# A change to a kernel

A Trainium2 kernel in raw Bass. Each change is traced through the code before it is run; then its result is given, and at the end why.

## The inputs

From the reference program:

~~~python
kernel_name = 'mk_vit_tower_cls_d1_tok_img768_r4_720362'
~~~

The reference program's inputs, by name, type and shape:

~~~text
x: float32 [16, 3, 96, 96]
cls_tok: float32 [1, 1, 192]
L0_tok_W_emb: float32 [768, 192]
L0_tok_b_emb: float32 [192]
L0_tok_pos_embedding: float32 [1, 37, 192]
L0_tok_cls_token: float32 [1, 1, 192]
L0_attn_qkv_w: float32 [576, 192]
L0_attn_out_w: float32 [192, 192]
L0_attn_anchor_q: float32 [1, 12, 192]
L0_attn_w_local: float32 []
L0_attn_w_stride: float32 []
L0_attn_w_global: float32 []
L0_ffn_Wg: float32 [192, 8]
L0_ffn_W1: float32 [8, 192, 768]
L0_ffn_b1: float32 [8, 768]
L0_ffn_W2: float32 [8, 768, 192]
L0_ffn_b2: float32 [8, 192]
~~~

## The kernel

This version passes the check below. Parts that the changes do not touch are left out, as marked.

~~~python
from contextlib import ExitStack
import numpy as np
import concourse.bass as bass
from concourse import mybir
F32 = mybir.dt.float32
F32R = mybir.dt.float32r
I32 = mybir.dt.int32
U32 = mybir.dt.uint32
ALU = mybir.AluOpType
ACT = mybir.ActivationFunctionType
AX = mybir.AxisListType
IMAGES = 16
CH, SIDE, PATCH = 3, 96, 16
GRID = SIDE // PATCH
D = 192
SEQ = GRID * GRID + 2
TOK = IMAGES * SEQ
PER = 3
GTOK = PER * SEQ
GROUPS = -(-IMAGES // PER)
HALF = D // 2
HEADS, HD = 12, 16
HH = HEADS // 2
ANCH = 12
HA = HH * ANCH
TW = 2 * HD
PAIRS = HALF // TW
KV = 2 * PER * TW
WIN, STRIDE = 12, 3
KS = 4
KCH = CH * PATCH * PATCH // 128
E, DF = 8, 768
FCH = DF // 128
TOP = 2
SLOTS = 128
REGION = -(-TOK // SLOTS)
EXTRA = (TOP * TOK - 1) // SLOTS
TILES = E + EXTRA
EMPTY = E * REGION
PASS = DF // 2
AHEAD = 4
WARM = 30
HEAD = 128
TAIL = D - HEAD
WIDE = D + TAIL
ROW = WIDE + 2
DIRECT = GROUPS - 3
REPEATS = ((0, 1, 2), (3, 4, 5), (6, 7))
BIAS_LO = 96
END = BIAS_LO + 1
NS = 6
NY = 3
SPREAD = 2
BLOCKS = -(-TOK // 128)
SPREAD_BANKS = (0, 1, 2, 3, 7)
EPS_LN = 1e-5
EPS_DEN = 1e-6
ROWS = IMAGES * GRID
def group(g):
    n = min(PER, IMAGES - PER * g)
    return g * GTOK, n * SEQ, n
CONSTS = {
# ... lines 63 to 80 left out
OFF = {}
# ... lines 82 to 85 left out
LOADED = _at
CONST_COLS = _at + TOK
def constants():
    c = np.zeros((128, CONST_COLS), np.float32)
    def put(name, a):
        p, n = CONSTS[name]
        c[:p, OFF[name]:OFF[name] + n] = a.reshape(p, n)
# ... lines 93 to 121 left out
def build(nc, x, cls_tok, w_emb, b_emb, pos_emb, cls0, qkv_w, out_w, anchor_q, w_loc, w_str, w_glo,
          wg, w1, b1, w2, b2, consts, out):
    sent = nc.dram_tensor("sent", (EMPTY + 1, SLOTS, ROW), F32).ap()
    sums = nc.dram_tensor("sums", (TOK + SLOTS, D), F32).ap()
    halves = nc.dram_tensor("halves", (2, E, DF), F32).ap()
    with ExitStack() as ctx:
        def pool(stack):
            def sb(name, shape, dt=F32):
                return stack.enter_context(nc.sbuf_tensor(name, shape, dt))
            return sb
        def sem(name):
            return ctx.enter_context(nc.semaphore(name))
        psum = ctx.enter_context(nc.psum_tensor("ps", [128, 8, 512], F32))
        ps = [psum[:, i, :] for i in range(8)]
# ... lines 136 to 145 left out
        row = sb("row", [GTOK, GROUPS, TOP, ROW])
# ... lines 147 to 157 left out
        topi = sb("topi", [GTOK, GROUPS, E], U32)
        sel = sb("sel", [GTOK, GROUPS, TOP, E])
        both = sb("both", [GTOK, GROUPS, E])
        run = sb("run", [GTOK, GROUPS + 1, E])
        pick = sb("pick", [GTOK, TOP, E])
        index = sb("index", [GTOK, GROUPS, TOP], U32)
        share = sb("share", [GTOK, GROUPS, 2])
        part = sb("part", [GTOK, E])
# ... lines 166 to 228 left out
        tab = sb("tab", [1, 2, EXTRA], I32)
        xs = sb("xs", [SLOTS, NS, ROW])
        xhi = sb("xhi", [128, 2, 2, SLOTS], F32R)
        xlo = sb("xlo", [128, 2, SLOTS], F32R)
        xend = sb("xend", [END, 2, SLOTS], F32R)
        hid = sb("hid", [SLOTS, DF])
        hidT = sb("hidT", [128, FCH, SLOTS])
        ys = sb("ys", [SLOTS, NY, D])
        token = sb("token", [SLOTS, TOK])
        which = sb("which", [SLOTS, SPREAD])
        hot = sb("hot", [SLOTS, SPREAD, TOK])
        before_last = h
        final = first
        def const(name):
            p, n = CONSTS[name]
            return cst[:p, OFF[name]:OFF[name] + n]
# ... lines 245 to 252 left out
        before = const("before")
        ident_in = sem("ident_in")
        consts_in = sem("consts_in")
        x_in = [sem(f"x_in{c}") for c in range(CH)]
        wemb_in = sem("wemb_in")
        qkvw_in = sem("qkvw_in")
        outw_in = sem("outw_in")
        pos_in = sem("pos_in")
        anc_in = sem("anc_in")
        wv_in = sem("wv_in")
        wg_in = sem("wg_in")
        w1_in = sem("w1_in")
        b1_in = sem("b1_in")
        bias_out = sem("bias_out")
        bias_in = sem("bias_in")
        dup_in = [sem(f"dup_in{i}") for i in range(len(REPEATS))]
        w2_in = sem("w2_in")
        w2_late = sem("w2_late")
        sent_blank = sem("sent_blank")
        sent_in = sem("sent_in")
        sums_in = sem("sums_in")
        token_in = sem("token_in")
        last_in = sem("last_in")
        added = sem("added")
        xs_in = [sem(f"xs_in{i}") for i in range(NS)]
        out_done = sem("out_done")
        pe_patch_turned = sem("pe_patch_turned")
        pe_base = sem("pe_base")
        pe_weights_turned = sem("pe_weights_turned")
        pe_embedded = sem("pe_embedded")
        pe_xhat_turned = sem("pe_xhat_turned")
        pe_qk = sem("pe_qk")
        pe_v = sem("pe_v")
        pe_key_sums = sem("pe_key_sums")
        pe_keys_turned = sem("pe_keys_turned")
        pe_queries_turned = sem("pe_queries_turned")
        pe_on_anchors = sem("pe_on_anchors")
        pe_keys_values = sem("pe_keys_values")
        pe_scores = sem("pe_scores")
# ... lines 292 to 299 left out
        pe_out_bias = sem("pe_out_bias")
# ... lines 301 to 332 left out
        dv_first = sem("dv_first")
        dv_w1_low = sem("dv_w1_low")
        dv_x_low = sem("dv_x_low")
        dv_hidden = sem("dv_hidden")
        dv_hidden_turned = sem("dv_hidden_turned")
# ... lines 338 to 381 left out
        def patches_of(wh, k):
            return xT[:, k, :].rearrange("p (b s) -> p b s", s=SEQ)[:, :, 2:SEQ].rearrange(
                "p b (i w) -> p w i b", w=GRID)[:, 3 * wh:3 * wh + 3]
        def patch_rows(c, wh):
            return xr[:, 3 * wh:3 * wh + 3, c * PATCH:(c + 1) * PATCH, :]
        def image_rows(c, wh):
            return ximg[:, c, :, 3 * PATCH * wh:3 * PATCH * (wh + 1)].rearrange("p y (w x) -> p w y x", x=PATCH)
        def load_rows(engine, c, i):
            engine.dma_start(ximg[i * IMAGES:(i + 1) * IMAGES, c].rearrange("p y w -> p (y w)"),
                             x.rearrange("b c (i y) w -> c i b (y w)", y=PATCH)[c, i]).then_inc(x_in[c], 16)
        def turned(u):
            return ps[u % 4][:, 0:3 * ROWS].rearrange("p (w i b) -> p w i b", w=3, b=IMAGES)
        def xhat_bank(g):
            return ps[7] if g >= 4 else ps[g % 2]
        def halves_of(bank, n):
            return bank.rearrange("p (i t) -> p i t", i=2)[:, :, 0:n]
        w1lo = w1s[:].bitcast(F32R)
        def patches_over(engine):
            engine.wait_ge(pe_patch_turned, 2 * KCH)
        def turning_over(engine):
            engine.wait_ge(pe_weights_turned, 6)
            engine.wait_ge(pe_base, 1)
        def embedding_over(engine):
            engine.wait_ge(pe_embedded, GROUPS)
        def store_block(engine, b):
            n = min(128, TOK - 128 * b)
            engine.wait_ge(dv_final, b + 1)
            engine.dma_start(out.rearrange("b s d -> (b s) d")[128 * b:128 * b + n, :], final[0:n, b, :]).then_inc(out_done, 16)
        def attention_over(engine):
            engine.wait_ge(pe_heads, GROUPS)
        @block.sync
        def _(sp):
# ... lines 414 to 437 left out
            sp.dma_start(sent.rearrange("r p c -> p r c"),
                         blank[:].unsqueeze(1).broadcast_to([SLOTS, EMPTY + 1, ROW])).then_inc(sent_blank, 16)
            sp.dma_start(sums[TOK:], blank[:, 0:D]).then_inc(sums_in, 16)
            def load_w2(e):
                sp.dma_start(w2s[:, e], w2[e].rearrange("(k p) c -> p k c", p=128)).then_inc(w2_in if e < AHEAD else w2_late, 16)
            for e in range(AHEAD):
                load_w2(e)
            sp.wait_ge(gp_bias_split, 2)
            sp.wait_ge(b1_in, 32)
            sp.dma_start(halves[0], b1hi[:].bitcast(F32)).then_inc(bias_out, 16)
            sp.dma_start(halves[1], b1lo[:].bitcast(F32)).then_inc(bias_out, 16)
            sp.wait_ge(bias_out, 32)
            sp.dma_start(w1s[TAIL:TAIL + 1, :, 1, :], halves[0:1]).then_inc(bias_in, 16)
            sp.dma_start(w1s[BIAS_LO:END, :, 1, :], halves[1:2]).then_inc(bias_in, 16)
            attention_over(sp)
            sp.dma_start(token[:], consts[:, LOADED:]).then_inc(token_in, 16)
            def repeat_high(e):
                sp.wait_ge(ac_w1_high, e + 1)
                batch = [e in b for b in REPEATS].index(True)
                sp.dma_start(w1hi[TAIL:128, e, 1, :].bitcast(F32), w1hi[0:TAIL, e, 1, :].bitcast(F32)).then_inc(dup_in[batch], 16)
            for e in REPEATS[0]:
                repeat_high(e)
            sp.wait_ge(sent_in, 16 * TOP * GROUPS)
            def load_tile(j):
                if j < E:
                    source = sent[j * REGION]
                else:
                    place_of = sp.value_load(tab[0:1, 1, j - E:j - E + 1], min_val=0, max_val=EMPTY)
                    source = sent[bass.ds(place_of, 1)].rearrange("r p c -> (r p) c")
                sp.dma_start(xs[:, j % NS, :], source).then_inc(xs_in[j % NS], 16)
            for j in range(3):
                load_tile(j)
            for e in REPEATS[1]:
                repeat_high(e)
            for j in range(3, NS):
                load_tile(j)
            for e in range(AHEAD, E):
                load_w2(e)
            for g in range(GROUPS):
                t0, n, _ = group(g)
                sp.wait_ge(dv_first, g + 1)
# ... lines 479 to 494 left out
        def _(pe):
            def hold_clock(bank, count):
                for _ in range(count):
                    pe.matmul(bank[:, 0:128], ones[:, 0:128], ones[:, 0:128], start=True, stop=True)
            pe.wait_ge(dv_one, 1)
            hold_clock(ps[4], WARM)
            pe.wait_ge(ident_in, 16)
            def turn_patches(k):
                for wh in range(2):
                    u = 2 * k + wh
                    if wh:
                        pe.wait_ge(ac_patch_rows, k // 2 + 1)
                    else:
                        pe.wait_ge(dv_patch_rows, k // 2 + 1)
                    if u >= 4:
                        pe.wait_ge(ac_patches if wh else dv_patches, k - 1)
                    for w in range(3):
                        last = pe.transpose(ps[u % 4][:, w * ROWS:(w + 1) * ROWS],
# ... lines 513 to 515 left out
            def embed_part(g, k):
                t0, n, _ = group(g)
                ins = pe.matmul(ps[6 + g % 2][0:n, 0:D], xT[:, k, t0:t0 + n], wemb[:, k, :],
                                start=(k == 0), stop=(k == KCH - 1))
                if k == KCH - 1:
                    ins.then_inc(pe_embedded, 1)
            def first_parts(k):
                if k == 0:
                    pe.wait_ge(wemb_in, 16)
                    pe.wait_ge(dv_class_zero, 1)
                pe.wait_ge(dv_patches, k + 1)
                pe.wait_ge(ac_patches, k + 1)
                for g in range(2):
                    embed_part(g, k)
            for k in range(KCH):
                turn_patches(k)
                if k == 1:
                    hold_clock(ps[4], 10)
                if k >= 2:
                    first_parts(k - 2)
                if k == 3:
                    hold_clock(ps[4], 4)
            first_parts(KCH - 2)
            pe.wait_ge(consts_in, 16)
# ... lines 540 to 544 left out
            def turn_projections():
                pe.wait_ge(qkvw_in, 16)
                for i in range(2):
                    for r3 in range(2):
                        if i == 1 and r3 == 1:
                            pe.wait_ge(ac_base, 1)
                        for r in range(3):
                            last = pe.transpose(ps[2 + 2 * i + r3][0:HALF, r * HALF:(r + 1) * HALF],
                                                qkvw[:, 3 * r3 + r, i * HALF:(i + 1) * HALF], ident[0:HALF, 0:HALF])
                        last.then_inc(pe_weights_turned, 1)
# ... lines 555 to 570 left out
            def embed(g):
                pe.wait_ge(dv_embedded, g - 1)
                for k in range(KCH):
                    embed_part(g, k)
            def xhat_turn(g):
                t0, n, _ = group(g)
                pe.wait_ge(ac_xhat, g + 1)
                if g >= 4:
                    pe.wait_ge(dv_embedded, GROUPS)
                    pe.wait_ge(ac_xhat_turned, g)
                elif g >= 2:
                    pe.wait_ge(ac_xhat_turned, g - 1)
                for i in range(2):
                    last = pe.transpose(xhat_bank(g)[0:HALF, i * GTOK:i * GTOK + n],
                                        xn[0:n, g, i * HALF:(i + 1) * HALF], ident[0:n, 0:n])
                last.then_inc(pe_xhat_turned, 1)
# ... lines 587 to 611 left out
            def project_out(g):
                t0, n, _ = group(g)
                pe.wait_ge(ac_heads, g + 1)
                pe.wait_ge(ac_from_anchors, min(g + 2, GROUPS))
                for i in range(2):
                    last = pe.matmul(ps[0][0:n, 0:D], oT[:, g % 2, i, 0:n], woT[:, i, :], start=(i == 0), stop=(i == 1))
                last.then_inc(pe_projected, 1)
# ... lines 619 to 644 left out
            def key_sums(g):
                t0, n, _ = group(g)
                pe.wait_ge(dv_features, g + 1)
                if g >= 1:
                    pe.wait_ge(dv_key_sums, g)
                else:
                    pe.wait_ge(ac_weights, 6)
                if g >= 3:
                    pe.wait_ge(dv_windows, 2 * (g - 2))
                pe.matmul(ps[4][0:n, 0:D], band[:, 0:n], ktok[:, g % KS, :], start=True, stop=True)
                pe.matmul(ps[4][0:n, D:2 * D], strided[0:n, 0:n], ktok[0:n, g % KS, :], start=True, stop=True).then_inc(pe_key_sums, 1)
            def turn_keys(g):
                t0, n, imgs = group(g)
                pe.wait_ge(ac_v, g + 1)
                for i in range(2):
                    keys = ktok[0:n, g % KS, i * HALF:(i + 1) * HALF]
                    c = i * (GTOK + PER)
                    pe.transpose(ps[3][0:HALF, c:c + n], keys, ident[0:n, 0:n])
                    last = pe.matmul(ps[3][0:HALF, c + n:c + n + imgs], keys, vmask[0:n, PER:PER + imgs], start=True, stop=True)
                last.then_inc(pe_keys_turned, 1)
# ... lines 665 to 701 left out
            def keys_values(g):
                n = group(g)[1]
                pe.wait_ge(gp_masked_values, 2 * (g + 1))
                if g >= 1:
                    pe.wait_ge(dv_windows, 2 * g)
                for i in range(2):
                    for r in range(PAIRS):
                        c = i * HALF + r * TW
                        last = pe.matmul(ps[5][TW * r:TW * (r + 1), i * KV:(i + 1) * KV], ktok[0:n, g % KS, c:c + TW],
                                         vm[0:n, g % 2, i, r].rearrange("p k c -> p (k c)"), start=True, stop=True)
                last.then_inc(pe_keys_values, 1)
# ... lines 713 to 730 left out
            def from_anchors(g):
                t0, n, _ = group(g)
                pe.wait_ge(dv_anchored, g + 1)
                for i in range(2):
                    last = pe.matmul(ps[0][0:HALF, i * GTOK:i * GTOK + n], aqT[:, i].rearrange("p h d -> p (h d)"),
                                     qas[:, g % 2, i, 0:n], start=True, stop=True)
                last.then_inc(pe_from_anchors, 1)
            def x2_turn(g):
                t0, n, _ = group(g)
                pe.wait_ge(ac_x2, g + 1)
                pe.wait_ge(ac_global_queries, min(g + 4, GROUPS))
                if g >= 1:
                    pe.wait_ge(dv_logits, g)
                for i in range(2):
                    last = pe.transpose(ps[1][0:HALF, i * GTOK:i * GTOK + n],
                                        row[0:n, g, 0, i * HALF:(i + 1) * HALF], ident[0:n, 0:n])
                last.then_inc(pe_x2_turned, 1)
            def logits(g):
                t0, n, _ = group(g)
                pe.wait_ge(ac_x2_turned, g + 1)
                for i in range(2):
                    last = pe.matmul(ps[1][0:n, 256:256 + E], x2T[:, g % 2, i, 0:n], wgs[:, i, :],
                                     start=(i == 0), stop=(i == 1))
                last.then_inc(pe_logits, 1)
            def places(g):
                t0, n, _ = group(g)
                pe.wait_ge(dv_both, 2 * g + 1)
                pe.wait_ge(dv_windows, 2 * min(g + 4, GROUPS))
                if g >= 1:
                    pe.wait_ge(dv_places, g)
                pe.matmul(ps[4][0:n, 0:E], before[0:n, 0:n], both[0:n, g, :], start=True, stop=False)
                pe.matmul(ps[4][0:n, 0:E], ones[0:GTOK, 0:n], run[:, g, :], start=False, stop=True).then_inc(pe_places, 1)
            def turn_combine(gs):
                pe.wait_ge(dv_combine, gs[-1] + 1)
                if gs[0] == 0:
                    pe.wait_ge(dv_windows, 2 * GROUPS)
                else:
                    pe.wait_ge(ac_combine_turned, 1)
                for g in gs:
                    n = group(g)[1]
                    last = pe.transpose(ps[5][0:E, (g - gs[0]) * GTOK:(g - gs[0]) * GTOK + n], comb[0:n, g, :], ident[0:n, 0:n])
                last.then_inc(pe_combine_turned, 1)
            def output_biases(gs):
                pe.wait_ge(ac_combine_turned, 1 if gs[0] == 0 else 2)
                if gs[0] == 0:
                    pe.wait_ge(dv_windows, 2 * GROUPS)
                    pe.wait_ge(ac_heads, GROUPS)
                else:
                    pe.wait_ge(dv_places, GROUPS)
                for g in gs:
                    t0, n, _ = group(g)
                    pe.matmul(ps[(6, 7, 4)[g // 2]][0:n, (g % 2) * 256:(g % 2) * 256 + D], cT[:, t0:t0 + n], b2s[:],
                              start=True, stop=True).then_inc(pe_out_bias, 1)
            for t in range(GROUPS + 5):
                if t == 3:
                    pe.wait_ge(wg_in, 32)
                if GROUPS < t <= GROUPS + 2:
                    hold_clock(ps[3], 2)
                if 0 <= t - 3 < GROUPS:
                    through_anchors(t - 3)
                    keys_values(t - 3)
                if t == 2:
                    hold_clock(ps[5], 4)
                if 0 <= t - 1 < GROUPS:
                    key_sums(t - 1)
# ... lines 796 to 798 left out
                if t == GROUPS + 2:
                    pe.wait_ge(ac_keys_turned, GROUPS)
                    hold_clock(ps[3], 4)
                if 0 <= t - 4 < GROUPS:
                    outputs(t - 4, 0)
                if t == GROUPS + 1:
                    hold_clock(ps[3], 2)
                if t == 3:
                    pe.wait_ge(ac_keys_turned, 3)
                    hold_clock(ps[3], 4)
                if 0 <= t - 3 < GROUPS:
                    scores(t - 3, 0)
# ... lines 811 to 818 left out
                if GROUPS <= t < GROUPS + 3:
                    hold_clock(ps[3], 2)
                if t == GROUPS + 3:
                    hold_clock(ps[3], 4)
                    pe.wait_ge(dv_h2, GROUPS - 1)
                    project_out(GROUPS - 1)
# ... lines 825 to 830 left out
                if t == GROUPS + 2:
                    hold_clock(ps[3], 4)
                if t == 3:
                    hold_clock(ps[3], 6)
                if 0 <= t - 3 < GROUPS:
                    scores(t - 3, 1)
                if 0 <= t - 5 < GROUPS:
                    logits(t - 5)
                if GROUPS <= t < GROUPS + 3:
                    hold_clock(ps[3], 2)
                if 0 <= t - 6 < GROUPS - 3:
                    places(t - 6)
                if 0 <= t - 4 < GROUPS - 1:
                    project_out(t - 4)
                if t == GROUPS + 3:
                    hold_clock(ps[3], 5)
                    places(GROUPS - 2)
                    turn_combine(range(4))
                if 1 <= t < GROUPS - 3:
                    embed(t + 3)
                if t < GROUPS:
                    project_qkv(t)
                if t == 0:
                    turn_anchors()
                    xhat_turn(1)
                    embed(2)
                    embed(3)
            hold_clock(ps[3], 5)
            places(GROUPS - 1)
            pe.wait_ge(dv_both, 2 * GROUPS)
            pe.matmul(ps[0][0:1, 0:E], ones[0:GTOK, 0:1], run[:, GROUPS, :], start=True, stop=True).then_inc(pe_counts, 1)
            hold_clock(ps[3], 2)
            output_biases(range(4))
            hold_clock(ps[3], 2)
            turn_combine(range(4, GROUPS))
            hold_clock(ps[3], 10)
            output_biases(range(4, GROUPS))
            hold_clock(ps[3], 6)
            def turn_tokens(j):
                pe.wait_ge(xs_in[j % NS], 16 * (j // NS + 1))
                if j >= 2:
                    pe.wait_ge(dv_x_low, j - 1)
                pe.transpose(ps[j % 2][:, 0:SLOTS], xs[:, j % NS, 0:HEAD], ident)
                pe.transpose(ps[j % 2][:, SLOTS:2 * SLOTS],
                             xs[:, j % NS, HEAD:WIDE],
                             ident).then_inc(pe_tile_turned, 1)
            def of_expert(weights, expert):
                return weights[:, bass.ds(expert, 1)].rearrange("p e f -> p (e f)")
            def hidden(j, expert):
                pe.wait_ge(ac_x_high, j + 1)
                pe.wait_ge(dv_x_low, j + 1)
                for c in range(2):
                    if j >= 1:
                        pe.wait_ge(dv_hidden if c else ac_hidden, j)
                    cols = slice(c * PASS, (c + 1) * PASS)
                    products = ((xhi[:, j % 2, 0, :], w1hi[:, :, 0, cols]),
                                (xlo[:, j % 2, :], w1hi[:, :, 0, cols]),
                                (xhi[:, j % 2, 0, :], w1lo[:, :, 0, cols]),
                                (xhi[:, j % 2, 1, :], w1hi[:, :, 1, cols]),
                                (xend[:, j % 2, :], w1lo[0:END, :, 1, cols]))
                    for n, (xx, ww) in enumerate(products):
                        last = pe.matmul(ps[2 + c][:, 0:PASS], xx, of_expert(ww, expert),
                                         start=(n == 0), stop=(n == len(products) - 1))
                    last.then_inc(pe_hidden, 1)
            def turn_hidden(j):
                if j >= 1:
                    pe.wait_ge(ac_hidden_turned, j)
                    pe.wait_ge(dv_hidden_turned, j)
                for c in range(2):
                    pe.wait_ge(dv_hidden if c else ac_hidden, j + 1)
                    for k in range(3):
                        last = pe.transpose(ps[4 + c][:, k * 128:(k + 1) * 128],
                                            hid[:, (3 * c + k) * 128:(3 * c + k + 1) * 128], ident)
                    last.then_inc(pe_hidden_turned, 1)
            def answers(j, expert):
                if j >= 2:
                    pe.wait_ge(ac_answers, j - 1)
                pe.wait_ge(ac_hidden_turned, j + 1)
                pe.wait_ge(dv_hidden_turned, j + 1)
                for k in range(FCH):
                    last = pe.matmul(ps[6 + j % 2][:, 0:D], hidT[:, k, :],
                                     of_expert(w2s[:, :, k, :], expert),
                                     start=(k == 0), stop=(k == FCH - 1))
                last.then_inc(pe_answers, 1)
            def spread(j):
                s = j - (TILES - SPREAD)
                pe.wait_ge(ac_answers, j + 1)
                pe.wait_ge(dv_hot, s + 1)
                for b, bank in enumerate(SPREAD_BANKS):
                    n = min(128, TOK - 128 * b)
                    ins = pe.matmul(ps[bank][0:n, 0:D], hot[:, s, 128 * b:128 * b + n], ys[:, j % NY, :],
                                    start=(s == 0), stop=(s == SPREAD - 1))
                    if s == SPREAD - 1:
                        ins.then_inc(pe_spread, 1)
            pe.wait_ge(dv_count, 1)
            turn_tokens(0)
            turn_tokens(1)
            pe.wait_ge(gp_own, 1)
            pe.wait_ge(bias_in, 32)
            experts = {}
            for j in range(TILES + 1):
                if j < E:
                    pe.wait_ge(ac_w1_high, j + 1)
                    pe.wait_ge(dv_w1_low, j + 1)
                    for batch, repeated in enumerate(REPEATS):
                        if j == repeated[0]:
                            pe.wait_ge(dup_in[batch], 16 * len(repeated))
                    experts[j] = pe.value_load(own[0:1, j:j + 1], min_val=0, max_val=E - 1)
                elif j < TILES:
                    if j == E:
                        pe.wait_ge(dv_tab, 1)
                    experts[j] = pe.value_load(tab[0:1, 0, j - E:j - E + 1], min_val=0, max_val=E - 1)
                if j < TILES:
                    hidden(j, experts[j])
                if j == 1:
                    pe.wait_ge(w2_in, 16 * AHEAD)
# ... lines 947 to 960 left out
        def _(ve):
            links = [0]
            def link(ins):
                links[0] += 1
                ins.then_inc(dv, 1)
                ve.wait_ge(dv, links[0])
# ... lines 967 to 974 left out
            def anchor_features():
                ve.wait_ge(anc_in, 32)
                ve.tensor_scalar(anc[1][:], anc[0][:], 0.0, None, ALU.min).then_inc(dv_anchors, 1)
                ve.wait_ge(ac_anchor_exp, 1)
                ve.scalar_tensor_tensor(anc[3][:], anc[0][:], 0.0, anc[2][:], ALU.max, ALU.add).then_inc(dv_anchors, 1)
# ... lines 980 to 987 left out
            def blend_from_largest():
                ve.wait_ge(wv_in, 48)
                link(ve.tensor_reduce(wv[:, 3:4], wv[:, 0:3], AX.X, ALU.max))
                ve.tensor_scalar(wvn[:, 0:3], wv[:, 0:3], wv[:, 3:4], None, ALU.subtract).then_inc(dv_band_diff, 1)
            def blend():
                ve.wait_ge(ac_band_exp, 1)
                link(ve.tensor_reduce(wv[:, 3:4], wv[:, 0:3], AX.X, ALU.add))
                link(ve.reciprocal(wvn[:, 3:4], wv[:, 3:4]))
                link(ve.tensor_scalar(wvn[:, 0:3], wv[:, 0:3], wvn[:, 3:4], None, ALU.mult))
            def blend_masks():
                ve.tensor_scalar(bandw[:], band[0:GTOK, :], wvn[:, 0:1], None, ALU.mult)
                for kind in range(2):
                    link(ve.tensor_scalar(pairw[:, kind * PER:(kind + 1) * PER, :],
                                          const("pair").unsqueeze(1).broadcast_to([HALF, PER, TW]),
                                          wvn[0:HALF, kind + 1:kind + 2], None, ALU.mult))
            def moments(g, n, src):
                link(ve.bn_stats(stats[0:n, g, :], src))
                ve.bn_aggr(mv[0:n, g, :], stats[0:n, g, :]).then_inc(dv_moments, 1)
            ve.wait_ge(ac_base, 1)
            def embedded(g):
                n = group(g)[1]
                ve.wait_ge(pe_embedded, g + 1)
                ve.tensor_tensor(h[0:n, g, :], ps[6 + g % 2][0:n, 0:D], hbase[0:n, :], ALU.add).then_inc(dv_embedded, 1)
                ve.wait_ge(dv_embedded, g + 1)
                moments(g, n, h[0:n, g, :])
# ... lines 1013 to 1015 left out
            def features(g):
                t0, n, _ = group(g)
                src = ps[2][0:n, 0:2 * D]
                ve.wait_ge(pe_qk, g + 1)
                ve.wait_ge(ac_exp, g + 1)
                if g >= KS:
                    ve.wait_ge(pe_keys_values, g - KS + 1)
                ve.scalar_tensor_tensor(qktok[0:n, g % KS, :], src, 1.0, qkexp[0:n, :], ALU.max, ALU.min).then_inc(dv_features, 1)
            def scaled_queries(g):
# ... lines 1025 to 1032 left out
                link(ve.tensor_reduce(den[0:n], prod[0:n].rearrange("p a (h d) -> p a h d", d=HD), AX.X, ALU.add))
                link(ve.tensor_scalar(den[0:n], den[0:n], EPS_DEN, None, ALU.max))
                link(ve.reciprocal(den[0:n], den[0:n]))
                if g >= 2:
# ... lines 1037 to 1040 left out
            def over_anchors(g):
                t0, n, imgs = group(g)
                r = reca[:, g % 2, :, 0:imgs]
                ve.wait_ge(pe_on_anchors, g + 1)
                link(ve.tensor_scalar(r, ps[0][0:HA, 256:256 + 2 * PER].rearrange("p (i b) -> p i b", i=2)[:, :, 0:imgs],
                                      EPS_DEN, None, ALU.max))
                link(ve.reciprocal(r, r))
                if g >= 2:
                    ve.wait_ge(pe_from_anchors, g - 1)
                ve.tensor_tensor(qas[:, g % 2, :, 0:n].rearrange("p i (b s) -> p i b s", s=SEQ),
                                 halves_of(ps[0][0:HA, 0:2 * GTOK], n).rearrange("p i (b s) -> p i b s", s=SEQ),
                                 r.unsqueeze(3).broadcast_to([HA, 2, imgs, SEQ]), ALU.mult).then_inc(dv_anchored, 1)
            def own_blocks(g):
                if g >= 2:
                    ve.wait_ge(pe_heads, g - 1)
                ve.wait_ge(pe_keys_values, g + 1)
                ve.tensor_tensor(kvb[:, g % 2].rearrange("p i k c -> p i (k c)"),
                                 ps[5][0:HALF, 0:2 * KV].rearrange("p (i c) -> p i c", i=2),
                                 pairw[:].rearrange("p k c -> p (k c)").unsqueeze(1).broadcast_to([HALF, 2, KV]),
                                 ALU.mult).then_inc(dv_keys_values, 1)
            def windows(g, i):
                t0, n, _ = group(g)
                ve.wait_ge(pe_scores, 2 * g + i + 1)
                ve.tensor_tensor(at[0:n, g % 2, HH * i:HH * (i + 1), 0:n].rearrange("p (r a) s -> p r a s", a=2),
                                 psum[0:n, 4:7, 0:2 * n].rearrange("p r (a s) -> p r a s", a=2),
                                 bandw[0:n, 0:n].unsqueeze(1).unsqueeze(1).broadcast_to([n, PAIRS, 2, n]),
                                 ALU.mult).then_inc(dv_windows, 1)
            def residual(g):
                t0, n, _ = group(g)
                ve.wait_ge(pe_projected, g + 1)
                ve.tensor_tensor(h[0:n, g, :], ps[0][0:n, 0:D], h[0:n, g, :], ALU.add).then_inc(dv_h2, 1)
                ve.wait_ge(dv_h2, g + 1)
                moments(g, n, h[0:n, g, :])
            def take_logits(g):
                n = group(g)[1]
                ve.wait_ge(pe_logits, g + 1)
                ve.tensor_copy(logit[0:n, g, :], ps[1][0:n, 256:256 + E]).then_inc(dv_logits, 1)
                ve.wait_ge(dv_logits, g + 1)
            def take_places(g):
                n = group(g)[1]
                ve.wait_ge(pe_places, g + 1)
                ve.tensor_copy(slot[0:n, g, :], ps[4][0:n, 0:E]).then_inc(dv_places, 1)
                ve.wait_ge(dv_places, g + 1)
# ... lines 1084 to 1099 left out
            def route_kept(g):
                route(g, logit[0:group(g)[1], g, :])
            def route_direct(g):
                ve.wait_ge(pe_logits, g + 1)
                route(g, ps[1][0:group(g)[1], 256:256 + E])
            def shares(g):
                n = group(g)[1]
                ve.wait_ge(ac_weight_exp, g + 1)
                link(ve.tensor_scalar(share[0:n, g, 1:2], share[0:n, g, 0:1], 1.0, None, ALU.add))
                link(ve.reciprocal(row[0:n, g, 0, WIDE:WIDE + 1], share[0:n, g, 1:2]))
                ve.wait_ge(gp_row, g + 1)
                link(ve.tensor_tensor(row[0:n, g, 1, WIDE:WIDE + 1], row[0:n, g, 0, WIDE:WIDE + 1], share[0:n, g, 0:1], ALU.mult))
            def send(g, placed):
                n = group(g)[1]
                choose = ve.tensor_tensor(pick[0:n], sel[0:n, g], placed.unsqueeze(1).broadcast_to([n, TOP, E]), ALU.mult)
                if g >= DIRECT:
                    choose.then_inc(dv_places, 1)
                    ve.wait_ge(dv_places, g + 1)
                else:
                    link(choose)
                with nc.allow_low_precision(reason="row numbers: whole, one term of each sum is not zero"):
                    ve.tensor_reduce(index[0:n, g, :], pick[0:n], AX.X, ALU.add).then_inc(dv_row, 1)
            def send_kept(g):
                send(g, slot[0:group(g)[1], g, :])
            def send_direct(g):
                ve.wait_ge(pe_places, g + 1)
                send(g, ps[4][0:group(g)[1], 0:E])
            def combine(g):
                n = group(g)[1]
                link(ve.tensor_scalar(part[0:n], sel[0:n, g, 0, :], row[0:n, g, 0, WIDE:WIDE + 1], None, ALU.mult))
                ve.scalar_tensor_tensor(comb[0:n, g, :], sel[0:n, g, 1, :], row[0:n, g, 1, WIDE:WIDE + 1], part[0:n],
                                        ALU.mult, ALU.add).then_inc(dv_combine, 1)
                ve.wait_ge(dv_combine, g + 1)
# ... lines 1133 to 1194 left out
            attention_over(ve)
            link(ve.tensor_scalar(xend[TAIL:BIAS_LO], ones[TAIL:BIAS_LO, 0:2].unsqueeze(2).broadcast_to([BIAS_LO - TAIL, 2, SLOTS]),
                                  0.0, None, ALU.mult))
            for r in (TAIL, BIAS_LO):
                link(ve.tensor_copy(xend[r:r + 1], ones[r:r + 1, 0:2].unsqueeze(2).broadcast_to([1, 2, SLOTS])))
            def weights_low(e):
                ve.wait_ge(ac_w1_high, e + 1)
                ve.tensor_tensor(w1lo[:, e, 0], w1s[:, e, 0], w1hi[:, e, 0].bitcast(F32), ALU.subtract)
                ve.tensor_tensor(w1lo[0:TAIL, e, 1], w1s[0:TAIL, e, 1], w1hi[0:TAIL, e, 1].bitcast(F32),
                                 ALU.subtract).then_inc(dv_w1_low, 1)
            ve.wait_ge(pe_counts, 1)
            ve.tensor_copy(counts[:], ps[0][0:1, 0:E]).then_inc(dv_count, 1)
# ... lines 1207 to 1212 left out
            link(ve.tensor_reduce(count, full[:], AX.X, ALU.add))
            link(ve.tensor_tensor(ge[:, 0, 0:E, :], count.unsqueeze(1).broadcast_to([1, E, E]),
                                  tri[0:1].rearrange("p (a b) -> p a b", a=E), ALU.mult))
            link(ve.tensor_reduce(start, ge[:, 0, 0:E, :], AX.X, ALU.add))
            link(ve.tensor_tensor(end, start, count, ALU.add))
            link(ve.tensor_scalar(rest, count, -1.0, float(REGION), ALU.mult, ALU.add))
            number = const("tile").rearrange("p (j e) -> p j e", e=E)
            link(ve.tensor_tensor(ge[:, 0], number, end.unsqueeze(1).broadcast_to([1, EXTRA, E]), ALU.is_ge))
            link(ve.tensor_tensor(ge[:, 1], ge[:, 0], rest.unsqueeze(1).broadcast_to([1, EXTRA, E]), ALU.mult))
            link(ve.tensor_reduce(tabf[:], ge[:], AX.X, ALU.add))
            link(ve.tensor_tensor(tabf[:, 1, :], tabf[:, 1, :], number[:, :, 0], ALU.add))
            link(ve.tensor_scalar(tabf[:, 0, :], tabf[:, 0, :], float(E - 1), None, ALU.min))
            link(ve.tensor_scalar(tabf[:, 1, :], tabf[:, 1, :], 1.0, float(EMPTY), ALU.add, ALU.min))
            ve.tensor_copy(tab[:], tabf[:]).then_inc(dv_tab, 1)
            def tokens_low(j):
                ve.wait_ge(ac_x_high, j + 1)
                if j >= 2:
                    ve.wait_ge(pe_hidden, 2 * (j - 1))
                ve.tensor_tensor(xlo[:, j % 2, :], ps[j % 2][:, 0:SLOTS], xhi[:, j % 2, 0].bitcast(F32), ALU.subtract)
                ve.tensor_tensor(xhi[TAIL:128, j % 2, 1, :], ps[j % 2][TAIL:128, SLOTS:2 * SLOTS],
                                 xhi[TAIL:128, j % 2, 1].bitcast(F32), ALU.subtract).then_inc(dv_x_low, 1)
            def one_hot(j):
                s = j - (TILES - SPREAD)
                if s == 0:
                    ve.wait_ge(token_in, 16)
                ve.wait_ge(pe_tile_turned, j + 1)
                link(ve.tensor_copy(which[:, s:s + 1], xs[:, j % NS, WIDE + 1:].bitcast(U32)))
                ve.tensor_scalar(hot[:, s, :], token[:], which[:, s:s + 1], None, ALU.is_equal).then_inc(dv_hot, 1)
            tokens_low(0)
            tokens_low(1)
            for g in range(GROUPS):
                t0, n, _ = group(g)
                ve.wait_ge(pe_out_bias, 2 * (g // 2) + 2)
                ve.tensor_tensor(first[0:n, g, :], ps[(6, 7, 4)[g // 2]][0:n, (g % 2) * 256:(g % 2) * 256 + D],
                                 h[0:n, g, :], ALU.add).then_inc(dv_first, 1)
            for j in range(TILES):
                ve.wait_ge(pe_hidden, 2 * j + 2)
                if j >= 1:
                    ve.wait_ge(pe_hidden_turned, 2 * j)
                ve.tensor_scalar(hid[:, PASS:DF], ps[3][:, 0:PASS], 0.0, None, ALU.max).then_inc(dv_hidden, 1)
                if j + 2 < TILES:
                    tokens_low(j + 2)
# ... lines 1255 to 1268 left out
        def _(ac):
# ... lines 1270 to 1289 left out
            def root(g, layer):
# ... lines 1291 to 1300 left out
                ac.wait_ge(ac_shift, u)
                dst, done = (xn[0:n, g, :], ac_xhat) if layer == 0 else (row[0:n, g, 0, 0:D], ac_x2)
                ac.activation(dst, h[0:n, g, :], ACT.Identity, scale=rstd[0:n, g:g + 1], bias=shift[0:n, g, 1:2]).then_inc(done, 1)
            def xhat_out(g):
                t0, n, _ = group(g)
                ac.wait_ge(pe_xhat_turned, g + 1)
                ac.activation(xhT[0:HALF, :, t0:t0 + n],
                              xhat_bank(g)[0:HALF, 0:2 * GTOK].rearrange("p (i t) -> p i t", i=2)[:, :, 0:n],
                              ACT.Copy).then_inc(ac_xhat_turned, 1)
            def weights_out(m):
                i, r3 = m // 2, m % 2
                ac.wait_ge(pe_weights_turned, m + 1)
                ac.activation(wT[0:HALF, i, 288 * r3:288 * (r3 + 1)], ps[2 + m][0:HALF, 0:288], ACT.Copy).then_inc(ac_weights, 1)
# ... lines 1314 to 1322 left out
            def anchors_out():
                ac.wait_ge(pe_weights_turned, 5)
                ac.activation(woT[:].rearrange("p i c -> p (i c)"), ps[4][0:HALF, 0:2 * D], ACT.Copy).then_inc(ac_weights, 1)
                ac.wait_ge(pe_weights_turned, 6)
                ac.activation(aqs[:], ps[5][0:GTOK, 160:160 + D], ACT.Copy).then_inc(ac_anchor_sum, 1)
                ac.activation(aq[:].rearrange("p i c -> p (i c)"), ps[5][0:HALF, 0:2 * HA], ACT.Copy).then_inc(ac_weights, 1)
            def heads_out(g):
                t0, n, _ = group(g)
                ac.wait_ge(pe_heads, g + 1)
                if g >= 2:
                    ac.wait_ge(pe_projected, g - 1)
                ac.activation(oT[:, g % 2, :, 0:n],
                              ps[7][0:HALF, 0:2 * GTOK].rearrange("p (i t) -> p i t", i=2)[:, :, 0:n], ACT.Copy).then_inc(ac_heads, 1)
# ... lines 1336 to 1352 left out
            def weight(g):
                t0, n, _ = group(g)
                ac.wait_ge(dv_top, g + 1)
                ac.activation(share[0:n, g, 0:1], top[0:n, g, 0:1], ACT.Exp, bias=top[0:n, g, 1:2],
                              scale=-1.0).then_inc(ac_weight_exp, 1)
            def x2_out(g):
                t0, n, _ = group(g)
                ac.wait_ge(pe_x2_turned, g + 1)
                if g >= 2:
                    ac.wait_ge(pe_logits, g - 1)
                ac.activation(x2T[:, g % 2, :, 0:n],
                              ps[1][0:HALF, 0:2 * GTOK].rearrange("p (i t) -> p i t", i=2)[:, :, 0:n],
                              ACT.Copy).then_inc(ac_x2_turned, 1)
            patches_over(ac)
            def combine_out(c):
                lo, hi = 4 * c * GTOK, (4 * GTOK, TOK)[c]
                ac.wait_ge(pe_combine_turned, c + 1)
                ac.activation(cT[:, lo:hi], ps[5][0:E, 0:hi - lo], ACT.Copy).then_inc(ac_combine_turned, 1)
            def weights_high(e):
                ac.activation(w1hi[:, e, 0], w1s[:, e, 0], ACT.Copy)
                ac.activation(w1hi[0:TAIL, e, 1], w1s[0:TAIL, e, 1], ACT.Copy).then_inc(ac_w1_high, 1)
# ... lines 1374 to 1435 left out
            def tokens_high(j):
                ac.wait_ge(pe_tile_turned, j + 1)
                if j >= 2:
                    ac.wait_ge(pe_hidden, 2 * (j - 1))
                ac.activation(xhi[:, j % 2], ps[j % 2][:, 0:2 * SLOTS].rearrange("p (i t) -> p i t", i=2), ACT.Copy)
                ac.activation(xend[0:TAIL, j % 2, :], ps[j % 2][0:TAIL, SLOTS:2 * SLOTS], ACT.Copy).then_inc(ac_x_high, 1)
            def weigh(j):
                ac.wait_ge(pe_answers, j + 1)
                if j >= NY:
                    ac.wait_ge(added, 16 * (j - NY + 1))
                ac.activation(ys[:, j % NY, :], ps[6 + j % 2][:, 0:D], ACT.Copy,
                              scale=xs[:, j % NS, WIDE:WIDE + 1]).then_inc(ac_answers, 1)
# ... lines 1448 to 1470 left out
        def _(po):
# ... lines 1472 to 1476 left out
            def link(ins, signal=gp):
                linked[id(signal)] = linked.get(id(signal), 0) + 1
                ins.then_inc(signal, 1)
                po.wait_ge(signal, linked[id(signal)])
# ... lines 1481 to 1489 left out
            for g in range(GROUPS):
                link(po.tensor_copy(row[:, g, :, WIDE + 1].bitcast(U32),
                                    const("number")[0:GTOK, g:g + 1].broadcast_to([GTOK, TOP])))
            link(po.memset(both[:], 0.0), gp_route_zero)
            link(po.memset(run[:, 0, :], 0.0), gp_route_zero)
            link(po.tensor_copy(run[0:1, 0, :], const("region")), gp_route_zero)
            po.wait_ge(b1_in, 32)
            link(po.tensor_copy(b1hi[:], b1s[:]), gp_bias_split)
            link(po.tensor_tensor(b1lo[:], b1s[:], b1hi[:].bitcast(F32), ALU.subtract), gp_bias_split)
            def copy_row(g):
                n = group(g)[1]
                po.wait_ge(ac_x2, g + 1)
                link(po.tensor_copy(row[0:n, g, :, D:WIDE], row[0:n, g, 0, HEAD:D].unsqueeze(1).broadcast_to([n, TOP, TAIL])))
                link(po.tensor_copy(row[0:n, g, 1, 0:D], row[0:n, g, 0, 0:D]), gp_row)
            def scatter(g):
                n = group(g)[1]
                po.wait_ge(dv_row, g + 1)
                for k in range(TOP):
                    po.indirect_dma_start(sent.rearrange("r p c -> (r p) c"),
                                          bass.IndirectOffsetOnAxis(ap=index[0:n, g, k:k + 1], axis=0),
                                          row[0:n, g, k, :], None).then_inc(sent_in, 16)
            patches_over(po)
            for g in range(GROUPS):
                t0, n, imgs = group(g)
                if g >= 4:
                    copy_row(g - 4)
                po.wait_ge(ac_v, g + 1)
                if g >= 2:
                    po.wait_ge(pe_keys_values, g - 1)
                for i in range(2):
                    v = vtok[0:n, g % 3, i * HALF:(i + 1) * HALF].rearrange("p (r c) -> p r c", c=TW)
                    link(po.tensor_tensor(vm[0:n, g % 2, i], v.unsqueeze(2).broadcast_to([n, PAIRS, 2 * PER, TW]),
                                          vmask[0:n, :].unsqueeze(1).unsqueeze(3).broadcast_to([n, PAIRS, 2 * PER, TW]),
                                          ALU.mult), gp_masked_values)
                if g == 0:
                    turning_over(po)
                    embedding_over(po)
                    link(po.memset(vexp[:], 0.0), gp_vexp_zero)
                if g >= 2:
# ... lines 1529 to 1545 left out
            for j in range(TILES - SPREAD):
# ... lines 1547 to 1549 left out
                po.indirect_dma_start(sums, bass.IndirectOffsetOnAxis(ap=xs[:, j % NS, WIDE + 1:].bitcast(U32), axis=0),
                                      ys[:, j % NY, :], None, compute_op=ALU.add).then_inc(added, 16)
            po.wait_ge(added, 16 * (TILES - SPREAD))
_INS = ["x", "cls_tok", "L0_tok_W_emb", "L0_tok_b_emb", "L0_tok_pos_embedding", "L0_tok_cls_token",
        "L0_attn_qkv_w", "L0_attn_out_w", "L0_attn_anchor_q", "L0_attn_w_local", "L0_attn_w_stride",
        "L0_attn_w_global", "L0_ffn_Wg", "L0_ffn_W1", "L0_ffn_b1", "L0_ffn_W2", "L0_ffn_b2"]
def kernel(**inputs):
# ... lines 1557 to 1560 left out
    for name in _INS:
        a = np.ascontiguousarray(inputs[name])
        arrays[f"in_{name}"] = a
        args.append(nc.dram_tensor(f"in_{name}", a.shape, mybir.dt.from_np(a.dtype), kind="ExternalInput").ap())
    arrays["in_constants"] = constants()
    args.append(nc.dram_tensor("in_constants", (128, CONST_COLS), F32, kind="ExternalInput").ap())
    args.append(nc.dram_tensor("out", (IMAGES, SEQ, D), F32, kind="ExternalOutput").ap())
# ... lines 1568 to 1571 left out
~~~

## The check

Each version is built for the chip and then run in the instruction-level simulator with its race detector on. The run must end, and the outputs must be finite and agree with the reference within bounds. A version can fail by a data race, a semaphore race, a deadlock, NaN or inf, wrong values, a read of memory that it has not written, or a refusal by the build. The simulator fills memory that was never written with NaN and refuses most reads of bytes that still belong to an earlier tile.

## Change 1, to the kernel above

~~~diff
--- before.py
+++ after.py
@@ -270,6 +270,7 @@
         w2_late = sem("w2_late")
         sent_blank = sem("sent_blank")
         sent_in = sem("sent_in")
+        sent_late = [sem(f"sent_late{i}") for i in range(4)]
         sums_in = sem("sums_in")
         token_in = sem("token_in")
         last_in = sem("last_in")
@@ -457,7 +458,9 @@
                 sp.dma_start(w1hi[TAIL:128, e, 1, :].bitcast(F32), w1hi[0:TAIL, e, 1, :].bitcast(F32)).then_inc(dup_in[batch], 16)
             for e in REPEATS[0]:
                 repeat_high(e)
-            sp.wait_ge(sent_in, 16 * TOP * GROUPS)
+            sp.wait_ge(sent_in, 16 * TOP * (GROUPS - 2))
+            for i in range(4):
+                sp.wait_ge(sent_late[i], 16)
             def load_tile(j):
                 if j < E:
                     source = sent[j * REGION]
@@ -863,13 +866,18 @@
             output_biases(range(4))
             hold_clock(ps[3], 2)
             turn_combine(range(4, GROUPS))
-            hold_clock(ps[3], 10)
+            pe.wait_ge(sent_late[0], 16)
+            hold_clock(ps[3], 4)
             output_biases(range(4, GROUPS))
-            hold_clock(ps[3], 6)
+            for i in range(1, 3):
+                pe.wait_ge(sent_late[i], 16)
+                hold_clock(ps[3], 3)
+            pe.wait_ge(sent_late[3], 16)
+            hold_clock(ps[3], 7)
             def turn_tokens(j):
                 pe.wait_ge(xs_in[j % NS], 16 * (j // NS + 1))
                 if j >= 2:
-                    pe.wait_ge(dv_x_low, j - 1)
+                    pe.wait_ge(dv_x_low, 2 * (j - 1))
                 pe.transpose(ps[j % 2][:, 0:SLOTS], xs[:, j % NS, 0:HEAD], ident)
                 pe.transpose(ps[j % 2][:, SLOTS:2 * SLOTS],
                              xs[:, j % NS, HEAD:WIDE],
@@ -878,17 +886,20 @@
                 return weights[:, bass.ds(expert, 1)].rearrange("p e f -> p (e f)")
             def hidden(j, expert):
                 pe.wait_ge(ac_x_high, j + 1)
-                pe.wait_ge(dv_x_low, j + 1)
                 for c in range(2):
                     if j >= 1:
                         pe.wait_ge(dv_hidden if c else ac_hidden, j)
                     cols = slice(c * PASS, (c + 1) * PASS)
                     products = ((xhi[:, j % 2, 0, :], w1hi[:, :, 0, cols]),
+                                (xhi[:, j % 2, 0, :], w1lo[:, :, 0, cols]),
                                 (xlo[:, j % 2, :], w1hi[:, :, 0, cols]),
-                                (xhi[:, j % 2, 0, :], w1lo[:, :, 0, cols]),
                                 (xhi[:, j % 2, 1, :], w1hi[:, :, 1, cols]),
                                 (xend[:, j % 2, :], w1lo[0:END, :, 1, cols]))
                     for n, (xx, ww) in enumerate(products):
+                        if c == 0 and n == 2:
+                            pe.wait_ge(dv_x_low, 2 * j + 1)
+                        if c == 0 and n == 3:
+                            pe.wait_ge(dv_x_low, 2 * j + 2)
                         last = pe.matmul(ps[2 + c][:, 0:PASS], xx, of_expert(ww, expert),
                                          start=(n == 0), stop=(n == len(products) - 1))
                     last.then_inc(pe_hidden, 1)
@@ -925,6 +936,7 @@
             pe.wait_ge(dv_count, 1)
             turn_tokens(0)
             turn_tokens(1)
+            hold_clock(ps[3], 5)
             pe.wait_ge(gp_own, 1)
             pe.wait_ge(bias_in, 32)
             experts = {}
@@ -1228,7 +1240,7 @@
                 ve.wait_ge(ac_x_high, j + 1)
                 if j >= 2:
                     ve.wait_ge(pe_hidden, 2 * (j - 1))
-                ve.tensor_tensor(xlo[:, j % 2, :], ps[j % 2][:, 0:SLOTS], xhi[:, j % 2, 0].bitcast(F32), ALU.subtract)
+                ve.tensor_tensor(xlo[:, j % 2, :], ps[j % 2][:, 0:SLOTS], xhi[:, j % 2, 0].bitcast(F32), ALU.subtract).then_inc(dv_x_low, 1)
                 ve.tensor_tensor(xhi[TAIL:128, j % 2, 1, :], ps[j % 2][TAIL:128, SLOTS:2 * SLOTS],
                                  xhi[TAIL:128, j % 2, 1].bitcast(F32), ALU.subtract).then_inc(dv_x_low, 1)
             def one_hot(j):
@@ -1507,7 +1519,8 @@
                 for k in range(TOP):
                     po.indirect_dma_start(sent.rearrange("r p c -> (r p) c"),
                                           bass.IndirectOffsetOnAxis(ap=index[0:n, g, k:k + 1], axis=0),
-                                          row[0:n, g, k, :], None).then_inc(sent_in, 16)
+                                          row[0:n, g, k, :],
+                                          None).then_inc(sent_in if g < GROUPS - 2 else sent_late[TOP * (g - GROUPS + 2) + k], 16)
             patches_over(po)
             for g in range(GROUPS):
                 t0, n, imgs = group(g)
~~~

### Trace

1. Hunks in diff order.
 a. Four semaphores `sent_late[0..3]` are added.
 b. SP's wait on `sent_in` drops from all groups to `GROUPS - 2` groups, followed by a wait of 16 on each `sent_late`.
 c. PE's tail: waits on `sent_late` go between clock-holding matmuls on `ps[3]`, whose counts change.
 d. `turn_tokens` waits `dv_x_low` for `2 * (j - 1)`.
 e. `hidden` loses its leading `dv_x_low` wait; products 1 and 2 swap; waits for `2 * j + 1` and `2 * j + 2` go in before products 2 and 3 of pass 0.
 f. `hold_clock(ps[3], 5)` follows `turn_tokens(1)`.
 g. `tokens_low` increments `dv_x_low` on both subtractions.
 h. `scatter` picks `sent_in` or one of `sent_late`.

2. Constants. GROUPS = ceil(16/3) = 6, SEQ = 38, TOK = 608, GTOK = 114. REGION = 5, EXTRA = 1215 // 128 = 9, TILES = 17. The last group has one image, so n = 38.

3. Do the scatter's indices and counts match SP's waits? Groups 0 to 3 make 8 DMAs at 16 each, so `sent_in` ends at 128. SP waits `16 * TOP * (GROUPS - 2)` = 128, the full total. For g = 4 the index `TOP * (g - GROUPS + 2) + k` gives 0 and 1; for g = 5 it gives 2 and 3. Each late semaphore has one DMA and is waited at 16. The Trainium skill's DMA page says that only the full 16 means all data has landed, and that DMAs sharing a semaphore can fill one another's partial count. Neither hazard arises here: 128 is the sum of every sharer, and each late DMA has its own semaphore. SP therefore still reads `sent` only after all 12 scatters.

4. Can PE's earlier waits close a cycle? PE stops at `sent_late[0]` before `output_biases(range(4, GROUPS))`. That scatter needs `dv_row` 5, from `send(4)`, and hence `places(4)`, which PE issued at t = GROUPS + 3. `sent_late[2]` and `[3]` need `dv_row` 6 and so `places(5)`, issued just before the counts matmul. Pool also needs `ac_x2` through `copy_row`, and PE has already passed `x2_turn`, which waits the same semaphore.

 Could the scatter depend on the output biases of groups 4 and 5, which now come after the first late wait? On DVE, the printed use of `pe_out_bias` is the `first` loop, after `tokens_low(1)`. That in turn needs `turn_tokens`, whose rows need every scatter, so the sends cannot sit behind it. ACT's `combine_out(1)` waits `pe_combine_turned` 2, and `turn_combine(range(4, GROUPS))` stands before the new wait. The call lines of the sends and the late scatters are in parts left out; no printed line points from them to `pe_out_bias`. No cycle appears.

5. The clock-holding matmuls write `ps[3][:, 0:128]`. Could another engine be reading bank 3? Its last attention reader is ACT's evacuation of the turned keys; `pe.wait_ge(ac_keys_turned, GROUPS)` at t = GROUPS + 2 orders that before these writes. The next reader is DVE's `hid[:, PASS:DF]` from `ps[3]`, which waits `pe_hidden` 2j + 2.

 For the new call after `turn_tokens(1)`, `hidden(0)` has not started, so `pe_hidden` is 0 and DVE cannot be there. `hidden(0, ...)` pass 1 then begins with `start=(n == 0)`; the skill's PSUM page says such a first matmul clears the bank's bits and overwrites, and that matmuls complete in program order. The leftovers cannot join the sum.

 Does `ones` still hold its data that late? DVE reads `ones[TAIL:BIAS_LO, 0:2]` after `attention_over(ve)`, and PE reads it for `run[:, GROUPS, :]`, so it outlives attention. Its allocation line is left out, and nothing printed overwrites it.

6. The new `dv_x_low` count. `tokens_low(j)` leaves 2j + 1 after `xlo` and 2j + 2 after the `xhi` tail. Calls run in order: 0 and 1 before the loop, then j + 2 from iteration j, up to 16. The final total is 34.
 For `turn_tokens(2)`, which rewrites `ps[0]`, the wait is 2: both subtractions of tile 0 are done. For tile 9, wait 16 means tiles 0 to 7 are done, and tile 7 was the last in `ps[1]`. For tile 16, wait 30 means tiles 0 to 14. ACT's reads of that bank are covered because `tokens_low` first waits `ac_x_high`, which rides on the second ACT read in a strict FIFO. Both increments come from one engine in order, so no value can be met by a different increment.

7. `hidden`, product by product. Product 0 reads `xhi[:, j % 2, 0, :]` and `w1hi`; `ac_x_high` j + 1 and `ac_w1_high` stand before it. Product 1 now reads the same `xhi` half and `w1lo[:, :, 0, cols]`, which DVE wrote under `dv_w1_low`, waited at `dv_w1_low, j + 1` for each of the first eight tiles. Later tiles use an expert whose weights are then all done.
 Product 2 reads `xlo` after 2j + 1. Product 3 reads `xhi[..., 1, :]`, whose partitions 64 to 127 DVE rewrites in place, after 2j + 2. Product 4 reads `xend`: its rows 0 to 63 come from ACT under `ac_x_high`, and its rows from 64 on were written by DVE earlier, with `link`, ahead of any `dv_x_low`. Pass 1 follows on the same queue, so its operands have already been waited for.
 The five pairs are the same set as before, so the sum keeps its terms. The start and stop flags use n and still fall on the first and last.

8. Did the removed leading wait guard anything else? Its other effect was to hold the write of `ps[2]` until DVE had finished `tokens_low(j)`. DVE reads `ps[j % 2]` there, bank 0 or 1, so PE writing bank 2 cannot collide. The previous tile's reader of `ps[2]` is covered by `ac_hidden` j, and of `ps[3]` by `dv_hidden` j. For tile 0, DVE's attention read of bank 2 in `features` is followed by `key_sums`, which waits `dv_features`; `dv_count`, waited later but still before `hidden(0)`, also comes after all of it on DVE.

9. Reuse of `xlo` and `xhi`. `tokens_low(j)` waits `pe_hidden` 2(j - 1), both passes of tile j - 2, before writing the same slot; `tokens_high` has the same line. At j = 16 this is 30. Could PE, stopped in the middle of `hidden(j)`, starve DVE? `tokens_low(j)` is issued in DVE iteration j - 2, needing `pe_hidden` 2(j - 2) + 2 and `pe_hidden_turned` 2(j - 2), both from tiles before j. The remaining PE loop body is left out, but it must issue `turn_tokens(j)` before `hidden(j)`, as the old wait needed that too. No hang follows.

10. Any missed waiter on a renumbered semaphore? The printed users of `dv_x_low` are all changed; printed `sent_in` has only SP. Left-out lines of ACT, Pool and `spread` cannot be checked. Added semaphores are four; the full list is not printed.

11. Weighing. No fault was found. The riskiest new access is product 1 to 3 of `hidden` starting before DVE has finished the tile's low parts; `pe.wait_ge(dv_x_low, 2 * j + 1)` and `2 * j + 2` close it. The remaining doubt lies in lines left out. The forecast is that the check will be passed.

Verdict before the run: it passes the check (chance of passing: 91 in 100).

### Result

The version passed the check. It also gave the right result on a Trainium2 chip.

## Why change 1 passed

A near version failed with a data race:

~~~text
PsumBankConflict: PSUM bank conflict (core 0): DVE READ(ps) and the earlier PE WRITE(ps) both use PSUM bank 4, partitions 0-31, and nothing orders them: the earlier instruction is PE instruction #770 and engine DVE is only synchronized with PE instructions through #765.
Prior Instruction I-1399 :  PE Matmult out=[dt.float32@ps_set+2048:[[4096, 128], [1, 128]]] in=[dt.float32@ones_set:[[256, 128], [1, 128]], dt.float32@ones_set:[[256, 128], [1, 128]]] start_tensor_calc=True stop_tensor_calc=True tile_size=(128, 128) tile_position=(0, 0) 
[cut]
~~~

From that version to this one:

~~~diff
--- before.py
+++ after.py
@@ -937,5 +937,5 @@
             turn_tokens(0)
             turn_tokens(1)
-            hold_clock(ps[4], 5)
+            hold_clock(ps[3], 5)
             pe.wait_ge(gp_own, 1)
             pe.wait_ge(bias_in, 32)
~~~

The easiest break is the new `hold_clock(ps[3], 5)` after `turn_tokens(1)`, because at that point DVE may still be reading output biases. `output_biases(range(4, GROUPS))` leaves groups 4 and 5 in `ps[4]`, since `(6, 7, 4)[g // 2]` gives 4. DVE's `first` loop reads them after waiting only for `pe_out_bias`, and nothing on PE waits for that read before the hold.

The near version wrote `ps[4]` there. Its message has a DVE read of bank 4 against an `ones` by `ones` PE matmul, #770, with DVE synchronized only through #765. The gap of five fits the five hold matmuls; that the DVE read is the `first` addition is likely, as its instruction is not shown.

Bank 3 has no such reader. Its attention evacuation is waited for by `pe.wait_ge(ac_keys_turned, GROUPS)`. Its next printed reader, `ve.tensor_scalar(hid[:, PASS:DF], ps[3][:, 0:PASS], ...)`, waits `pe_hidden` 2, which comes after the holds on PE. The skill's PSUM page supplies both rules: two engines on one bank and quadrant must be ordered, and matmuls complete in program order. `start=(n == 0)` discards the leftovers.

The trace in hindsight. Step 5 decided it: it named bank 3's previous and next readers and the waits on each side. One detail of step 10 is wrong: it lists `spread` among left-out lines, but `spread` is printed in full and waits on neither renumbered semaphore. No step that the verdict rests on proved false. Recounted: `sent_in` ends at 128, `dv_x_low` at 34, and the waits of 2, 16 and 30 for tiles 2, 9 and 16 hold. Step 11 named the early products as the riskiest access, while the near version shows that the bank of the added hold was at least as delicate; the trace did not mention the biases still pending in `ps[4]`. Steps 4, 5, 9 and 10 rested partly on left-out lines: the send and scatter calls, the key evacuation, the rest of PE's loop and unseen waiters. The pass settles those doubts for the checked run, and the chip's right result agrees.

To carry over. When dummy matmuls are added to keep PE busy, check the bank they write for a reader on another engine that is still pending at that point, and for the wait that orders its next reader after them.
